# A change to a kernel

A Trainium2 kernel in raw Bass for eight cores. Each change is traced through the code before it is run; then its result is given, and at the end why.

## The inputs

From the reference program:

~~~python
kernel_name = 'mk_vit_tower_cls_d1_tok_img512_d41d87'
~~~

The reference program's inputs, by name, type and shape, before any split over the cores:

~~~text
x: float32 [16, 32, 32, 29]
cls_tok: float32 [1, 1, 512]
L0_tok_W: float32 [29, 512]
L0_attn_log_lambda: float32 [128]
L0_attn_B: float32 [128, 512]
L0_attn_C: float32 [512, 128]
L0_attn_log_dt: float32 []
L0_ffn_Wa: float32 [3, 160, 160]
L0_ffn_ba: float32 [3, 160]
L0_ffn_Ws: float32 [3, 160, 160]
L0_ffn_bs: float32 [3, 160]
~~~

## The kernel

This version passes the check below. Parts that the changes do not touch are left out, as marked.

~~~python
import math
from contextlib import ExitStack
import numpy as np
import concourse.bass as bass
from concourse import mybir
F32 = mybir.dt.float32
F32R = mybir.dt.float32r
BF16 = mybir.dt.bfloat16
I32 = mybir.dt.int32
ALU = mybir.AluOpType
ACT = mybir.ActivationFunctionType
AX = mybir.AxisListType
P = 128
# ... lines 14 to 17 left out
BLK = 32
NB = P // BLK
# ... lines 20 to 30 left out
KF = 64
MAGIC = 1.5 * 2.0 ** 23
C_IDENT, C_NTRI, C_SLOT, C_NIBW, C_HOT, C_VAR, C_ROW, C_END = np.cumsum(
    [0, P, P, SLOTS, FIELDS * NIB, NIB, 8, 1]).tolist()
F_MAIN, F_MAIN_REM, F_REM_MAIN, F_REM, F_W3, F_B3, F_END = np.cumsum([0, 2 * P, 2 * BLK, 2 * P, P, 3 * BLK, 1]).tolist()
# ... lines 36 to 42 left out
def constants(pe, batch):
    k = np.zeros((P, C_END), np.float32)
    i = np.arange(P)
    k[:, C_IDENT:C_NTRI] = np.eye(P)
    k[:, C_NTRI:C_SLOT] = -(i[:, None] >= i[None, :]).astype(np.float32)
# ... lines 48 to 51 left out
    k[:, C_VAR:C_ROW] = wide.var(axis=1).reshape(8, P).T
    k[:, C_ROW] = i < batch
    return k
def after(eng, sem, count):
    if count > 0:
        eng.wait_ge(sem, count)
def vit_layer(nc, x_rep, x_nat, bw, lam, consts, peT_in, pe, wc, cls, ffn, wf, out):
    BATCH, D = out.shape[0], out.shape[2]
    TOK = out.shape[1] - 1
    NS = P
    F = x_nat.shape[1]
    GT = GROUP
    TPG = GT // P
    TILES = TOK // P
    G = BATCH * TOK // GT
# ... lines 67 to 73 stand in the diff
    def tile0(g):
        return TPG * ((g - 1) // BATCH)
    def h_index(g, c):
        return c if g == 1 else 1 + TPG * (g - 1) + c
    more = []
# ... lines 79 to 84 left out
    with ctx:
        def sb(name, shape, dt=F32):
            return ctx.enter_context(nc.sbuf_tensor(name, shape, dt))
        def sem(name):
            return ctx.enter_context(nc.semaphore(name))
        BW = sb("BW", [P, DC, RG])
        W4T = sb("W4T", [P, DC, NB, BLK])
        lam_sb = sb("lam_sb", [P, 2 + NS + TILES])
        t_col = lam_sb[:, 2 + NS:]
        log_decay = sb("log_decay", [P, 2 + NS])
        k_sb = sb("k_sb", [P, C_END])
        ident = k_sb[:, C_IDENT:C_NTRI]
        slot_no, hot = k_sb[:, C_SLOT:C_NIBW], k_sb[:, C_HOT:C_VAR]
        nib_w = k_sb[:, C_NIBW:C_HOT]
        var_pe = k_sb[:, C_VAR:C_ROW]
        row_mask = k_sb[:, C_ROW:C_END]
        ntri_bf = sb("ntri_bf", [P, P], BF16)
        ones_bf = sb("ones_bf", [P, P], BF16)
        mean_ones = sb("mean_ones", [P, P])
        ones5 = sb("ones5", [P, TPG + 1])
        peT = sb("peT", [P, TILES, DC, P])
        pe_sb = sb("pe_sb", [P, TILES, D])
        BW2 = sb("BW2", [P, DC, RG])
        pe_u = sb("pe_u", [P, TILES, RG])
# ... lines 109 to 115 stand in the diff
        ratio = sb("ratio", [P, TOK])
        weight = sb("weight", [P, TILES, NS])
        cls_sb = sb("cls_sb", [P, D + DC])
        cls_st, cls_mv, cls_ve, cls_sd = (sb(n, [P, w]) for n, w in (("cls_st", 6), ("cls_mv", 2), ("cls_ve", 1), ("cls_sd", 1)))
        root_of_one = sb("root_of_one", [P, 1])
        cls_r = sb("cls_r", [P, 4])
        clsT = sb("clsT", [P, DC])
        carry_cls = sb("carry_cls", [P, 1])
        stateT_cls = sb("stateT_cls", [P, P])
        ffn_sb = sb("ffn_sb", [P, F_END])
        w2_main = ffn_sb[:, F_MAIN:F_MAIN_REM].rearrange("p (m k) -> p m k", m=2)
        w2_main_rem = ffn_sb[:, F_MAIN_REM:F_REM_MAIN].rearrange("p (m k) -> p m k", m=2)
        w2_rem_main = ffn_sb[:, F_REM_MAIN:F_REM].rearrange("p (m k) -> p m k", m=2)
        w2_rem = ffn_sb[:, F_REM:F_W3]
        w3 = ffn_sb[:, F_W3:F_B3].rearrange("p (k r) -> p k r", k=3)
        b3 = ffn_sb[0:3 * BLK, F_B3:F_END]
        wf_sb = sb("wf_sb", [KF, 8, P])
        w_feat = sb("w_feat", [KF, 8, P], F32R)
        xr = sb("xr", [P, G, GT])
        xT = sb("xT", [P, G, GT], F32R)
# ... lines 136 to 139 left out
        state_in = sb("state_in", [P, 2, TPG, NS])
# ... lines 141 to 168 left out
        y3 = sb("y3", [3 * BLK, SLOTS])
        y3m = sb("y3m", [SLOTS, 3, 3, 2])
        res, res_up, res_int = sb("res", [SLOTS, 3]), sb("res_up", [SLOTS, 2]), sb("res_int", [SLOTS, 2])
        delta = sb("delta", [SLOTS, DELTA + 1], BF16)
        bank = [ctx.enter_context(nc.psum_tensor(f"bank{n}", [P, 512], F32)) for n in range(8)]
        ps_scan = bank[2]
        ps_h = bank[3:5]
# ... lines 176 to 189 stand in the diff
            sem(n) for n in ("cls_step", "cls_root", "clsT_ready", "cls_state", "cls_ready"))
        pe_proj, pe_copied = sem("pe_proj"), sem("pe_copied")
        w_hi, w_split, wf_hi, wf_split, rows_zeroed, bf_ready = (
            sem(n) for n in ("w_hi", "w_split", "wf_hi", "wf_split", "rows_zeroed", "bf_ready"))
        first_hi, first_split, x_hi, x_split, u_ready, w_doubled = (
            sem(n) for n in ("first_hi", "first_split", "x_hi", "x_split", "u_ready", "w_doubled"))
        var_summed, var_shifted, ve1_ready, sd1_ready = (sem(n) for n in ("var_summed", "var_shifted", "ve1_ready", "sd1_ready"))
        root1 = [sem(f"root1_{n}") for n in range(4)]
        state_scaled, state_turned, stateT_ready = (sem(n) for n in ("state_scaled", "state_turned", "stateT_ready"))
        h_ready, h_added, h_centre, h_squared, ve2_ready, sd2_ready, scale_done, o_scaled = (
            sem(n) for n in ("h_ready", "h_added", "h_centre", "h_squared", "ve2_ready", "sd2_ready", "scale_done", "o_scaled"))
        root2 = [sem(f"root2_{n}") for n in range(4)]
        thr_step, thr_ready, marks_done, row_masked, both_done, masks_done, active_done, sum_done = (
            sem(n) for n in ("thr_step", "thr_ready", "marks_done", "row_masked", "both_done", "masks_done", "active_done", "sum_done"))
        hits_done, max_done, nib_done, op_step, op_done, op_hi, op_split, feat_done, rows_ready = (
            sem(n) for n in ("hits_done", "max_done", "nib_done", "op_step", "op_done", "op_hi", "op_split", "feat_done", "rows_ready"))
        slots_ready, slot_done, over_step, over_ready = (
            sem(n) for n in ("slots_ready", "slot_done", "over_step", "over_ready"))
        sel_ready, gather_ready, selT_ready, gather_copied, selT_copied = (
            sem(n) for n in ("sel_ready", "gather_ready", "selT_ready", "gather_copied", "selT_copied"))
        l1_ready, l1_rem_ready, relu1, relu1_rem, l2_ready, relu2 = (
            sem(n) for n in ("l1_ready", "l1_rem_ready", "relu1", "relu1_rem", "l2_ready", "relu2"))
        y3_parts, y3_biased, y3_ready = (sem(n) for n in ("y3_parts", "y3_biased", "y3_ready"))
        y3_masked, res_done, res_rounded, res_back, delta_ready, spread_ready, o_done = (
            sem(n) for n in ("y3_masked", "res_done", "res_rounded", "res_back", "delta_ready", "spread_ready", "o_done"))
        o_stored, o_restored = sem("o_stored"), sem("o_restored")
        block = ctx.enter_context(nc.Block())
# ... lines 217 to 223 stand in the diff
            first = 1 + P * tile0(g)
            return out[(g - 1) % BATCH, first:first + GT, :].rearrange("(c p) d -> p c d", p=P)
        @block.sync
        def _(sp):
            def load_x(part, groups):
                a, b = groups
                sp.dma_start(xr[:, a:b, :], x_rep[:, a * GT:b * GT].rearrange("p (g n) -> p g n", n=GT)
# ... lines 231 to 259 stand in the diff
                sp.dma_start(rows_of(g), o_sb[:, h_index(g, 0):h_index(g, TPG), :]).then_inc(o_stored, 16)
                if g == 1:
                    sp.dma_start(out[:, 0, :], o_sb[0:BATCH, TPG, :]).then_inc(o_stored, 16)
            sp.wait_ge(o_scaled, G)
            mine = slice(h_index(G, 0), h_index(G, TPG))
            for cols in (slice(0, OUT_LO), slice(RES_END, D)):
                sp.dma_start(rows_of(G)[:, :, cols], o_sb[:, mine, cols]).then_inc(o_stored, 16)
            sp.wait_ge(o_done, G)
            sp.dma_start(rows_of(G)[:, :, OUT_LO:RES_END], o_sb[:, mine, OUT_LO:RES_END]).then_inc(o_stored, 16)
            sp.wait_ge(o_stored, 16 * STORES)
            sp.wait_ge(over_ready, 1)
            again = sp.value_load(over_flag[0:1, 0:1], min_val=0, max_val=1)
            with sp.If(again > 0):
                sp.wait_ge(o_done, PASSES)
                for g in range(1, G + 1):
                    sp.dma_start(rows_of(g)[:, :, OUT_LO:RES_END],
                                 o_sb[:, h_index(g, 0):h_index(g, TPG), OUT_LO:RES_END]).then_inc(o_restored, 16)
                sp.dma_start(out[:, 0, :], o_sb[0:BATCH, TPG, :]).then_inc(o_restored, 16)
                sp.wait_ge(o_restored, 16 * (G + 1))
            sp.nop()
        @block.gpsimd
        def _(pool):
            g_ = nc.gpsimd
# ... lines 283 to 291 stand in the diff
                pool.wait_ge(ld_xr[min(g - 1, 2)], 16)
                g_.tensor_scalar(xT[:, g - 1, :], xr[:, g - 1, :], 1.0, None, ALU.mult).then_inc(x_hi, 1)
                pool.wait_ge(x_hi, g - 1)
                g_.tensor_tensor(xT[64:P, g - 1, :], xr[64:P, g - 1, :], xT[64:P, g - 1, :].bitcast(F32), ALU.subtract
                                 ).then_inc(x_split, 1)
                pool.wait_ge(x_split, g - 1)
            split_x(2)
            pool.wait_ge(ld_k, 16)
            g_.tensor_copy(ntri_bf[:, :], k_sb[:, C_NTRI:C_SLOT]).then_inc(bf_ready, 1)
            pool.wait_ge(bf_ready, 1)
            pool.wait_ge(wf_hi, 1)
            r = slice(BLK, KF)
            g_.tensor_tensor(w_feat[r, :, :], wf_sb[r, :, :], w_feat[r, :, :].bitcast(F32), ALU.subtract).then_inc(wf_split, 1)
            pool.wait_ge(wf_split, 1)
            for g in range(1, G + 1):
                if g + 2 <= G:
                    split_x(g + 2)
                nt, T, mine = tiles(g), slice(0, tiles(g)), own(g)
                pool.wait_ge(root2[3], g)
                g_.tensor_scalar(out_scale[:, mine], rs2[:, 3, T], 1.0, None, ALU.add)
                g_.tensor_tensor(out_bias[:, mine], h_neg[:, mine], rs2[:, 3, T], ALU.mult).then_inc(scale_done, 1)
                g_.tensor_tensor(op_c[:, T, :], h1[:, mine, X_OP:X_OP + 2], h_neg[:, mine].unsqueeze(2).to_broadcast([P, nt, 2]), ALU.add
                                 ).then_inc(op_step, 1)
                pool.wait_ge(op_step, g)
                g_.tensor_tensor(op_y[:, T, :], op_c[:, T, :], rs2[:, 3, T].unsqueeze(2).to_broadcast([P, nt, 2]), ALU.mult
# ... lines 317 to 319 left out
                g_.tensor_copy(feat[:, T, 4:8:2], op_y[:, T, :]).then_inc(op_hi, 1)
                pool.wait_ge(op_hi, g)
                g_.tensor_tensor(feat[:, T, 5:8:2], op_y[:, T, :], feat[:, T, 4:8:2].bitcast(F32), ALU.subtract).then_inc(op_split, 1)
                if g < G:
# ... lines 324 to 326 left out
                    for c in range(nt):
                        ins = g_.tensor_scalar(sel[:, g % 2, c, :], slot_no, slot_of[:, h_index(g, c):h_index(g, c) + 1], None, ALU.is_equal)
                    ins.then_inc(sel_ready, 1)
        @block.scalar
        def _(act):
            a = nc.scalar
            act.wait_ge(ld_lam, 16)
# ... lines 334 to 346 stand in the diff
            def sqrt1(g):
                act.wait_ge(ve1_ready, g)
                a.activation(sd1[:, :], ve1[:, :], ACT.Sqrt).then_inc(sd1_ready, 1)
            def sqrt2(g):
                act.wait_ge(ve2_ready, g)
                a.activation(sd2[:, 0:tiles(g)], ve2[:, 0:tiles(g)], ACT.Sqrt).then_inc(sd2_ready, 1)
            def square(g, c):
                i = h_index(g, c)
                act.wait_ge(h_added, i + 1)
                a.activation(o_sb[:, i, :], h1[:, i, :], ACT.Square, bias=h_sum[:, i:i + 1], scale=-float(D), accum_out=h_sq[:, i:i + 1]
# ... lines 357 to 364 left out
            def copy_gather(n, g):
                act.wait_ge(gather_ready, n)
                a.copy(featT[:, :], ps_c[0:KF, P:P + SLOTS])
                if tiles(g) > TPG:
                    after(act, spread_ready, n - 1)
                    a.copy(selT[:, TPG, :], ps_c[0:SLOTS, 3 * P:4 * P])
                after(act, y3_masked, n - 1)
                a.copy(slot_mask[:, :], ps_c[0:SLOTS, 2 * P:2 * P + 2]).then_inc(gather_copied, 1)
# ... lines 373 to 377 left out
            def copy_selT(n):
                act.wait_ge(selT_ready, n)
                after(act, spread_ready, n - 1)
                a.copy(selT[:, 0:TPG, :], ps_sel[0:SLOTS, :].rearrange("p (c t) -> p c t", t=P)).then_inc(selT_copied, 1)
            def hidden2(n):
                act.wait_ge(l2_ready, n)
                after(act, y3_parts, n - 1)
                a.activation(hid2[:, :, :], ps_hid[:, 0:3, :], ACT.Relu).then_inc(relu2, 1)
            def bias_y3(n):
                act.wait_ge(ld_ffn, 16)
# ... lines 388 to 404 stand in the diff
                g, e = s + 1, s + 2
                if s == 0:
                    square(g, 0)
# ... lines 408 to 416 stand in the diff
                elif s < G - 1:
                    square(g, 0)
                    sqrt1(e)
                    square(g, 1)
                    copy_gather(s, s)
# ... lines 422 to 429 left out
                elif s == G - 1:
# ... lines 431 to 453 left out
                    copy_selT(n)
                    hidden2(n)
                    bias_y3(n)
            act.nop()
        @block.vector
# ... lines 459 to 464 stand in the diff
            v.tensor_scalar(log_decay[:, :], lam_sb[:, 0:2 + NS], lam_sb[:, 1:2], -1.0, ALU.mult, ALU.mult).then_inc(ld_step, 1)
            v.tensor_scalar(rate[:, :], lam_sb[:, 0:1], lam_sb[:, 1:2], 0.0, ALU.mult, ALU.max).then_inc(ld_step, 1)
            dve.wait_ge(ld_step, 2)
            v.tensor_scalar(log_decay[:, :], log_decay[:, :], 0.0, None, ALU.min).then_inc(ld_step, 1)
            def clip(n):
                for c in range(TPG * n, TPG * (n + 1)):
                    ins = v.tensor_scalar(weight[:, c, :], log_decay[:, 2:2 + NS], t_col[:, c:c + 1], -30.0, ALU.mult, ALU.max)
                ins.then_inc(clip_done, 1)
            def clip_turned(n):
                cols = slice(GT * n, GT * (n + 1))
                v.tensor_scalar(ratio[:, cols], t_row[:, cols], log_decay[:, 0:1], 30.0, ALU.mult, ALU.add).then_inc(room_left, 1)
                dve.wait_ge(room_left, n + 1)
# ... lines 477 to 503 stand in the diff
                dve.wait_ge(cls_step, 1)
                v.bn_aggr(cls_mv[:, :], cls_st[:, :]).then_inc(cls_step, 1)
                dve.wait_ge(cls_step, 2)
                v.tensor_scalar(clsT[:, :], cls_sb[:, D:D + DC], cls_mv[:, 0:1], None, ALU.subtract).then_inc(clsT_ready, 1)
                v.tensor_scalar(cls_ve[:, :], cls_mv[:, 1:2], EPS, None, ALU.add).then_inc(cls_step, 1)
            def cls_norm(k):
# ... lines 510 to 512 left out
                elif k == 1:
                    dve.wait_ge(cls_step, 4)
                    v.tensor_tensor(cls_r[:, 1:2], cls_r[:, 0:1], cls_r[:, 0:1], ALU.mult).then_inc(cls_step, 1)
                elif k == 2:
                    dve.wait_ge(cls_step, 5)
                    v.scalar_tensor_tensor(cls_r[:, 2:3], cls_r[:, 1:2], -0.5, cls_ve[:, :], ALU.mult, ALU.mult).then_inc(cls_step, 1)
                else:
                    dve.wait_ge(cls_step, 6)
                    v.scalar_tensor_tensor(cls_r[:, 3:4], cls_r[:, 2:3], 1.5, cls_r[:, 0:1], ALU.add, ALU.mult).then_inc(cls_step, 1)
            def cls_carry():
                dve.wait_ge(cls_step, 7)
                dve.wait_ge(cls_state, 1)
                v.tensor_tensor(carry_cls[:, :], bank[7][:, 0:1], cls_r[:, 3:4], ALU.mult).then_inc(cls_step, 1)
                dve.wait_ge(cls_step, 8)
                v.tensor_copy(stateT_cls[:, :], carry_cls[:, 0:1].to_broadcast([P, P])).then_inc(cls_ready, 1)
            def u_var(g):
                dve.wait_ge(u_ready, g)
                dve.wait_ge(ld_xn[min(g - 1, 2)], 16)
                for c in range(TPG):
                    ins = v.scalar_tensor_tensor(q_prod[:, c, :], u_tile(c)[:, NS:NS + F], 1.0 / D, x_in[:, g - 1, c, :],
                                                 ALU.mult, ALU.mult, accum_out=q_sum[:, c:c + 1])
                ins.then_inc(var_summed, 1)
            def u_var_pe(g):
                t0 = tile0(g)
                dve.wait_ge(var_summed, g)
                v.tensor_tensor(ve1[:, :], q_sum[:, :], var_pe[:, t0:t0 + TPG], ALU.add).then_inc(var_shifted, 1)
            def u_var_eps(g):
                dve.wait_ge(var_shifted, g)
                v.tensor_scalar(ve1[:, :], ve1[:, :], 0.0, EPS, ALU.max, ALU.add).then_inc(ve1_ready, 1)
            def newton(k, sems, n, t, sd, ve, nt):
# ... lines 543 to 546 left out
                elif k == 1:
                    ins = v.tensor_tensor(t[:, 1, 0:nt], t[:, 0, 0:nt], t[:, 0, 0:nt], ALU.mult)
                elif k == 2:
                    ins = v.scalar_tensor_tensor(t[:, 2, 0:nt], t[:, 1, 0:nt], -0.5, ve, ALU.mult, ALU.mult)
                else:
                    ins = v.scalar_tensor_tensor(t[:, 3, 0:nt], t[:, 2, 0:nt], 1.5, t[:, 0, 0:nt], ALU.add, ALU.mult)
# ... lines 553 to 563 left out
            def u_scale(g, c):
# ... lines 565 to 567 left out
                ins = v.scalar_tensor_tensor(state_in[:, g % 2, c, :], u_tile(c)[:, 0:NS], rs1[:, 3, c:c + 1],
                                             weight[:, tile0(g) + c, :], ALU.mult, ALU.mult)
                ins.then_inc(state_scaled, 1)
            def recur(g, part):
                cols = slice(part * GT // 2, (part + 1) * GT // 2)
# ... lines 573 to 577 left out
                elif tile0(g):
# ... lines 579 to 584 left out
                v.tensor_tensor_scan(stateT[:, g % 2, cols], ratio[:, first + cols.start:first + cols.stop], ps_scan[:, cols],
                                     start, ALU.mult, ALU.add).then_inc(stateT_ready, 1)
            def h_add(g, c):
                i = h_index(g, c)
                dve.wait_ge(h_ready, i + 1)
                base = pe_sb[:, tile0(g) + c, :] if c < TPG else cls_sb[:, 0:D]
                if c < TPG:
                    dve.wait_ge(ld_pe[(tile0(g) + c) // 2], 16)
                v.scalar_tensor_tensor(h1[:, i, :], ps_h[i % 2][:, :], 1.0, base, ALU.mult, ALU.add,
                                       accum_out=h_sum[:, i:i + 1]).then_inc(h_added, 1)
            def h_eps(g):
                dve.wait_ge(h_squared, h_index(g, tiles(g) - 1) + 1)
                v.tensor_scalar(ve2[:, 0:tiles(g)], h_sq[:, own(g)], 1.0 / D ** 3, EPS, ALU.mult, ALU.add).then_inc(ve2_ready, 1)
                v.tensor_scalar(h_neg[:, own(g)], h_sum[:, own(g)], -1.0 / D, None, ALU.mult).then_inc(h_centre, 1)
            def h_norm(g):
                T, mine = slice(0, tiles(g)), own(g)
                dve.wait_ge(root2[3], g)
                dve.wait_ge(h_centre, g)
                v.scalar_tensor_tensor(thr[:, T], ve2[:, T], HALF, rs2[:, 3, T], ALU.mult, ALU.mult).then_inc(thr_step, 1)
                dve.wait_ge(thr_step, g)
                v.tensor_tensor(thr[:, T], thr[:, T], h_neg[:, mine], ALU.subtract).then_inc(thr_ready, 1)
            def mark_active(g):
                nt, T, mine = tiles(g), slice(0, tiles(g)), own(g)
                dve.wait_ge(thr_ready, g)
                v.tensor_tensor(marks[:, T, :], h1[:, mine, 0:3], thr[:, T].unsqueeze(2).to_broadcast([P, nt, 3]), ALU.is_gt
                                ).then_inc(marks_done, 1)
                for c in range(nt):
                    ins = v.scalar_tensor_tensor(first_hit[:, c, :], h1[:, h_index(g, c), ALU_LO:ALU_LO + FIELDS * NIB],
                                                 thr[:, c:c + 1], nib_w, ALU.is_gt, ALU.mult)
                    if c == 0:
                        dve.wait_ge(marks_done, g)
                        if nt > TPG:
                            v.tensor_tensor(marks[:, TPG, :], marks[:, TPG, :], row_mask.to_broadcast([P, 3]), ALU.mult
                                            ).then_inc(row_masked, 1)
                            dve.wait_ge(row_masked, 1)
                        v.tensor_tensor(both[:, T, :], marks[:, T, 1:3], marks[:, T, 0:1].to_broadcast([P, nt, 2]), ALU.mult
                                        ).then_inc(both_done, 1)
                    elif c == 1:
# ... lines 623 to 625 left out
                    elif c == 2:
                        dve.wait_ge(masks_done, g)
                        after(dve, slots_ready, g - 1)
                        v.tensor_tensor(active[:, T], masks[:, mine, 0].bitcast(F32), masks[:, mine, 1].bitcast(F32), ALU.add
# ... lines 630 to 632 left out
                v.tensor_tensor_scan(active_sum[:, T], ones5[:, T], active[:, T], 0.0, ALU.mult, ALU.add).then_inc(sum_done, 1)
            def features(g, k):
                nt, T, mine = tiles(g), slice(0, tiles(g)), own(g)
                if k == 0:
                    dve.wait_ge(hits_done, g)
                    v.reduce_max(hit_max[:, T, :], first_hit[:, T, :].rearrange("p c (f k) -> p c f k", f=FIELDS), axis=AX.X
                                 ).then_inc(max_done, 1)
                elif k == 1:
                    dve.wait_ge(max_done, g)
                    v.tensor_scalar(hit_pos[:, T, :], hit_max[:, T, :], -1.0, float(NIB), ALU.mult, ALU.add).then_inc(nib_done, 1)
                elif k == 2:
                    dve.wait_ge(nib_done, g)
                    v.scalar_tensor_tensor(feat[:, T, 0:4], hit_max[:, T, :], 0.0, hit_pos[:, T, :], ALU.is_gt, ALU.mult
                                           ).then_inc(feat_done, 1)
                else:
# ... lines 648 to 650 left out
                    for m in range(2):
                        ins = v.tensor_tensor(
                            feat_rows[:, mine, 0:KF].rearrange("p c (d f) -> p c d f", d=2)[:, :, :, NFEAT * m:NFEAT * (m + 1)],
                            feat[:, T, :].bitcast(F32).unsqueeze(2).to_broadcast([P, nt, 2, NFEAT]),
                            masks[:, mine, m:m + 1].bitcast(F32).unsqueeze(3).to_broadcast([P, nt, 2, NFEAT]), ALU.mult)
                    ins.then_inc(rows_ready, 1)
            def number_slots(g):
                nt, T = tiles(g), slice(0, tiles(g))
                dve.wait_ge(slots_ready, g)
                v.scalar_tensor_tensor(slot_of[:, own(g)], active[:, T], SLOT_BASE, ps_sel[:, 0:nt], ALU.mult, ALU.add
                                       ).then_inc(slot_done, 1)
                v.tensor_scalar(over[:, g - 1:g], ps_sel[:, 8:9], float(SLOTS), None, ALU.is_gt).then_inc(over_step, 1)
# ... lines 663 to 670 left out
            def result(n, k):
                if k == 0:
                    dve.wait_ge(y3_ready, n)
                    dve.wait_ge(gather_copied, n)
                    v.tensor_tensor(y3m[:, :, :, :].rearrange("p o k m -> p k o m"),
                                    ps_c[0:SLOTS, 0:3 * BLK].rearrange("p (k r) -> p k r", k=3)[:, :, 0:6].rearrange("p k (o m) -> p k o m", m=2),
                                    slot_mask[:, :].unsqueeze(1).unsqueeze(1).to_broadcast([SLOTS, 3, 3, 2]), ALU.mult).then_inc(y3_masked, 1)
                elif k == 1:
                    dve.wait_ge(y3_masked, n)
                    v.reduce_sum(res[:, :], y3m[:, :, :, :].rearrange("p o k m -> p o (k m)"), axis=AX.X).then_inc(res_done, 1)
                elif k == 2:
                    dve.wait_ge(res_done, n)
                    v.tensor_scalar(res_up[:, :], res[:, 0:2], 0.0, MAGIC, ALU.max, ALU.add).then_inc(res_rounded, 1)
                elif k == 3:
                    dve.wait_ge(res_rounded, n)
                    v.tensor_scalar(res_int[:, :], res_up[:, :], -MAGIC, float(NIB - 1), ALU.add, ALU.min).then_inc(res_back, 1)
                    after(dve, spread_ready, n - 1)
                    v.tensor_scalar(delta[:, 2 * NIB:DELTA], res[:, 2:3], HALF, HALF, ALU.is_gt, ALU.mult)
                else:
                    dve.wait_ge(res_back, n)
                    v.tensor_tensor(delta[:, 0:2 * NIB].rearrange("p (o k) -> p o k", o=2),
                                    hot[0:SLOTS, :].unsqueeze(1).to_broadcast([SLOTS, 2, NIB]),
                                    res_int[:, :].unsqueeze(2).to_broadcast([SLOTS, 2, NIB]), ALU.is_equal).then_inc(delta_ready, 1)
            def add_result(n, g):
                nt = tiles(g)
                dve.wait_ge(spread_ready, n)
                dve.wait_ge(o_scaled, g)
                cols = o_sb[:, own(g), OUT_LO:OUT_LO + DELTA]
                v.scalar_tensor_tensor(cols, ps_c[:, 0:nt * DELTA].rearrange("p (c k) -> p c k", k=DELTA), 2.0, cols,
                                       ALU.mult, ALU.add).then_inc(o_done, 1)
            cls_mean()
# ... lines 702 to 709 stand in the diff
            u_var_eps(1)
            for k in range(4):
                newton1(k, 1)
                cls_norm(k)
            dve.wait_ge(weight_ready, 1)
            u_scale(1, 0)
            cls_carry()
# ... lines 717 to 723 stand in the diff
            h_add(1, 0)
            h_add(1, 1)
            u_var(2)
            u_var_pe(2)
            u_var_eps(2)
            for s in range(G + 1):
# ... lines 730 to 761 left out
                elif s < G - 1:
# ... lines 763 to 800 left out
                elif s == G - 1:
# ... lines 802 to 832 left out
                if g == G:
                    dve.wait_ge(over_step, G)
                    v.reduce_max(over_any[:, :], over[:, :], axis=AX.X).then_inc(over_step, 1)
# ... lines 836 to 839 left out
            with dve.If(again > 0):
                dve.wait_ge(o_stored, 16 * STORES)
                for n, g, j in more:
                    v.tensor_scalar(slot_more[:, 0:tiles(g)], slot_of[:, own(g)], float(-SLOTS * j), None, ALU.add
# ... lines 844 to 849 left out
            v.memset(over_any[:, :], 0.0)
        @block.tensor
        def _(pe_):
            t = nc.tensor
            pe_.wait_ge(ones_ready, 1)
# ... lines 855 to 867 stand in the diff
                ins.then_inc(pe_proj, 1)
# ... lines 869 to 877 stand in the diff
                pe_.wait_ge(pe_copied, tile0(g) + c + 1)
                t.matmul(u_tile(c), ident, pe_u[:, tile0(g) + c, :], start=True, stop=False)
                ins = t.matmul(u_tile(c), xT[:, g - 1, c * P:(c + 1) * P], r_x[:, :], start=False, stop=True)
                if c == TPG - 1:
                    ins.then_inc(u_ready, 1)
            def scan(g):
                after(pe_, stateT_ready, 2 * (g - 1))
                for c in range(TPG):
                    pe_.wait_ge(state_scaled, TPG * (g - 1) + c + 1)
                    t.transpose(ps_scan[:, c * P:(c + 1) * P], state_in[:, g % 2, c, :], ident).then_inc(state_turned, 1)
            def hidden(g, c):
                i = h_index(g, c)
                if c < TPG:
                    pe_.wait_ge(stateT_ready, 2 * (g - 1) + 2 * c // TPG + 1)
                after(pe_, h_added, i - 1)
                if c < TPG:
                    t.matmul(ps_h[i % 2][:, :], xT[:, g - 1, c * P:(c + 1) * P], w_x[:, :], start=True, stop=False)
                    t.matmul(ps_h[i % 2][:, :], stateT[:, g % 2, c * P:(c + 1) * P], CT, start=False, stop=True
                             ).then_inc(h_ready, 1)
                else:
                    pe_.wait_ge(cls_ready, 1)
                    t.matmul(ps_h[i % 2][:, :], stateT_cls[:, :], CT, start=True, stop=True).then_inc(h_ready, 1)
            def keep_busy(n):
                pe_.wait_ge(h_added, h_index(G, TPG) - 1)
                for _ in range(n):
                    t.matmul(ps_h[h_index(G, TPG) % 2][:, :], xT[:, G - 1, 0:P], w_x[:, :], start=True, stop=True)
# ... lines 904 to 911 left out
            def gather(n, g):
# ... lines 913 to 919 left out
                if nt > TPG:
                    t.transpose(ps_c[0:SLOTS, 3 * P:4 * P], sel[:, n % 2, TPG, :].bitcast(F32), ident)
# ... lines 922 to 925 left out
            def turn_selection(n, g):
                after(pe_, selT_copied, n - 1)
                for c in range(TPG):
                    ins = t.transpose(ps_sel[0:SLOTS, c * P:(c + 1) * P], sel[:, n % 2, c, :].bitcast(F32), ident)
# ... lines 930 to 937 left out
            def layer2(n):
# ... lines 939 to 950 left out
                for k in range(4):
                    ins = t.matmul(ps_hid[BLK * k:BLK * (k + 1), 2, :], w2_main_rem[:, k % 2, :], hid1[:, k, :],
                                   start=False, stop=True)
                ins.then_inc(l2_ready, 1)
            def layer3(n):
                pe_.wait_ge(relu2, n)
                for k in range(3):
                    ins = t.matmul(ps_c[BLK * k:BLK * (k + 1), 0:SLOTS], w3[:, k, :], hid2[:, k, :], start=True, stop=True)
                ins.then_inc(y3_parts, 1)
            def turn_result(n):
                pe_.wait_ge(y3_biased, n)
                t.transpose(ps_c[0:SLOTS, 0:3 * BLK], y3[:, :], ident[0:3 * BLK, 0:3 * BLK]).then_inc(y3_ready, 1)
            def spread(n, g):
                pe_.wait_ge(delta_ready, n)
                pe_.wait_ge(selT_copied, n)
# ... lines 966 to 991 stand in the diff
            hidden(1, 1)
            embed(2, 2)
            embed(2, 3)
            hidden(1, 2)
            hidden(1, 3)
            for s in range(G + 1):
                g, e = s + 1, s + 2
                if s == 1:
                    pe_.wait_ge(wf_split, 1)
                    pe_.wait_ge(wf_hi, 1)
# ... lines 1002 to 1011 stand in the diff
                    hidden(e, 1)
                    hidden(e, 2)
                    hidden(e, 3)
                elif s < G - 1:
                    gather(s, s)
# ... lines 1017 to 1020 left out
                    hidden(e, 0)
                    layer3(s)
                    if e < G:
                        for c in range(TPG):
                            embed(e + 1, c)
                    count(g)
                    turn_result(s)
                    hidden(e, 1)
                    hidden(e, 2)
                    spread(s, s)
                    hidden(e, 3)
                elif s == G - 1:
# ... lines 1033 to 1063 left out
def ffn_layout(Wa, ba, Ws, bs):
    pipes = ((Wa, ba), (Ws, bs))
    w = np.zeros((P, F_END), np.float32)
    wf = np.zeros((2, BLK, 8, P), np.float32)
    main, main_rem = np.zeros((P, 2, P), np.float32), np.zeros((P, 2, BLK), np.float32)
    rem_main, rem = np.zeros((P, 2, P), np.float32), np.zeros((P, P), np.float32)
    w3 = np.zeros((P, 3, BLK), np.float32)
    for m, (wm, bm) in enumerate(pipes):
        main[:, m, :] = wm[1, 0:P, 0:P].T
        main_rem[:, m, :] = wm[1, P:, 0:P].T
        for q in range(2):
            k = 2 * q + m
            r = slice(BLK * k, BLK * (k + 1))
            rem_main[r, q, :] = wm[1, 0:P, P:].T
            rem[r, r] = wm[1, P:, P:].T
            for chunk, cols, rows in ((k, slice(0, P), slice(0, P)), (4, r, slice(P, P + BLK))):
                for d in range(2):
                    f = wf[d, NFEAT * m:NFEAT * (m + 1), chunk, cols]
# ... lines 1082 to 1085 left out
            for d in range(2):
                wf[d, NFEAT * m + 8, 5 + q, :] = bm[1, 0:P]
                wf[d, NFEAT * m + 8, 7, r] = bm[1, P:]
        for o, row, q in ((0, RESULT, 0), (1, RESULT, 1), (2, RESULT + 1, 1)):
            r = slice(BLK * (2 * q + m), BLK * (2 * q + m + 1))
# ... lines 1091 to 1095 left out
    return w, wf.reshape(2 * BLK, 8, P)
def kernel(x, cls_tok, L0_tok_W, L0_attn_log_lambda, L0_attn_B, L0_attn_C, L0_attn_log_dt,
# ... lines 1098 to 1104 left out
    W, B, C = np.asarray(L0_tok_W), np.asarray(L0_attn_B), np.asarray(L0_attn_C)
    cls_row = np.asarray(cls_tok).reshape(-1)
    D, NS = W.shape[1], B.shape[0]
    DC = D // P
    def chunks(a):
        return a.T.reshape(DC, P, -1).transpose(1, 0, 2)
    W_pad = np.zeros((BLK, D), np.float32)
    W_pad[:feats] = W
    lam = np.zeros((P, 2 + NS + tok // P), np.float32)
    lam[:, 0] = np.asarray(L0_attn_log_lambda)
    lam[:, 1] = np.asarray(L0_attn_log_dt)
    lam[:, 2:2 + NS] = np.asarray(L0_attn_log_lambda)[None, :]
    lam[:, 2 + NS:] = 1 + np.arange(tok).reshape(-1, P).T
    pe = position_table(tok, D)
    pe_centred = (pe.astype(np.float64) - pe.astype(np.float64).mean(axis=1, keepdims=True)).astype(np.float32)
    ffn, wf = ffn_layout(*(np.asarray(a) for a in (L0_ffn_Wa, L0_ffn_ba, L0_ffn_Ws, L0_ffn_bs)))
    shared = {
        "bw": np.concatenate([chunks(B), chunks(W_pad)], axis=2),
        "lam": lam,
        "consts": constants(pe, share),
        "peT": pe_centred.reshape(tok // P, P, DC, P).transpose(3, 0, 2, 1),
        "pe": pe,
        "wc": np.concatenate([np.tile(W_pad, (NB, 1)), C.T], axis=1),
        "cls": np.concatenate([np.tile(cls_row[None, :], (P, 1)), cls_row.reshape(DC, P).T], axis=1),
        "ffn": ffn,
        "wf": wf,
# ... lines 1131 to 1133 left out
    for c in range(CORES):
        x_nat = x[c * share:(c + 1) * share].reshape(share, -1, GROUP, feats).transpose(1, 0, 2, 3)
        x_nat = np.ascontiguousarray(x_nat).reshape(share * tok, feats)
        x_pad = np.zeros((BLK, share * tok), np.float32)
        x_pad[:feats] = x_nat.T
        maps.append(dict(x_rep=np.tile(x_pad, (NB, 1)), x_nat=x_nat, **shared))
    names = ("x_rep", "x_nat", "bw", "lam", "consts", "peT", "pe", "wc", "cls", "ffn", "wf")
# ... lines 1141 to 1144 left out
    return np.concatenate([r.results[c]["out"] for c in range(CORES)], axis=0)
~~~

## The check

Each version is built for the chip and then run in the instruction-level simulator with its race detector on. The run must end, and the outputs must be finite and agree with the reference within bounds. A version can fail by a data race, a semaphore race, a deadlock, NaN or inf, wrong values, a read of memory that it has not written, or a refusal by the build. The simulator fills memory that was never written with NaN and refuses most reads of bytes that still belong to an earlier tile.

## Change 1, to the kernel above

~~~diff
--- before.py
+++ after.py
@@ -67,7 +67,7 @@
     HALVES = TILES // TPG
     DC = D // P
     RG = NS + BLK
-    WARM, WARM_MORE = 7, 3
+    WARM, WARM_MORE, WARM_ON = 7, 3, 14
     assert D == 512 and F <= BLK - 1 and TILES == 2 * TPG
     def tiles(g):
         return TPG + 1 if g == 1 else TPG
@@ -109,7 +109,8 @@
         wc_sb = sb("wc_sb", [P, 2 * D])
         W4, CT = wc_sb[:, 0:D], wc_sb[:, D:2 * D]
         w_x = sb("w_x", [P, D], F32R)
-        w_mean = sb("w_mean", [P, BLK])
+        col_mean = sb("col_mean", [P, RG])
+        lo_rows = sb("lo_rows", [P, 1])
         r_x = sb("r_x", [P, RG], F32R)
         rate = sb("rate", [P, 1])
         t_row = sb("t_row", [P, TOK])
@@ -176,14 +177,14 @@
         ps_hid = bank[5][:, 0:4 * SLOTS].rearrange("p (k n) -> p k n", k=4)
         ps_c = bank[6]
         ps_sel = bank[7]
-        ld_bw, ld_lam, ld_k, ld_wc, ld_cls, ld_ffn, ld_wf = (
-            sem(n) for n in ("ld_bw", "ld_lam", "ld_k", "ld_wc", "ld_cls", "ld_ffn", "ld_wf"))
-        ld_peT = [sem(f"ld_peT{n}") for n in range(TILES // 2)]
+        ld_bw, ld_lam, ld_ident, ld_k, ld_wc, ld_cls, ld_ffn, ld_wf = (
+            sem(n) for n in ("ld_bw", "ld_lam", "ld_ident", "ld_k", "ld_wc", "ld_cls", "ld_ffn", "ld_wf"))
+        peT_turned, peT_copied = sem("peT_turned"), sem("peT_copied")
         ld_pe = [sem(f"ld_pe{n}") for n in range(TILES // 2)]
         ld_xr = [sem(f"ld_xr{n}") for n in range(3)]
         ld_xn = [sem(f"ld_xn{n}") for n in range(3)]
-        ones_ready, w_mean_ready, w_mean_sum, w_centred, r_ready, r_part, r_split = (
-            sem(n) for n in ("ones_ready", "w_mean_ready", "w_mean_sum", "w_centred", "r_ready", "r_part", "r_split"))
+        ones_ready, mean_ready, mean_copied, w_centred, b_centred, r_ready, r_part, r_split = (
+            sem(n) for n in ("ones_ready", "mean_ready", "mean_copied", "w_centred", "b_centred", "r_ready", "r_part", "r_split"))
         lam_exp, ld_step, clip_done, decay_exp, weight_ready, t_ready, room_left = (
             sem(n) for n in ("lam_exp", "ld_step", "clip_done", "decay_exp", "weight_ready", "t_ready", "room_left"))
         cls_step, cls_root, clsT_ready, cls_state, cls_ready = (
@@ -217,7 +218,9 @@
         def u_tile(c):
             return bank[0][:, c * RG:(c + 1) * RG] if c < TPG - 1 else bank[1][:, 0:RG]
         def ps_pe(k):
-            return bank[(3 if k < TPG else 5) + k % 2][:, 0:RG]
+            return (bank[3 + k % 2] if k < TPG else bank[5])[:, 0:RG]
+        def ps_turn(k):
+            return bank[7] if (k % 2 == 0) == (k >= TPG) else bank[2 if k < TPG else 6]
         def own(g):
             return slice(h_index(g, 0), h_index(g, 0) + tiles(g))
         def rows_of(g):
@@ -231,29 +234,24 @@
                              ).then_inc(ld_xr[part], 16)
                 sp.dma_start(x_in[:, a:b, :, :],
                              x_nat[a * GT:b * GT, :].rearrange("(g c p) f -> p g c f", p=P, c=TPG)).then_inc(ld_xn[part], 16)
-            def load_peT(n):
-                sp.dma_start(peT[:, 2 * n:2 * n + 2, :, :], peT_in[:, 2 * n:2 * n + 2, :, :]).then_inc(ld_peT[n], 16)
             def load_pe(n):
                 sp.dma_start(pe_sb[:, 2 * n:2 * n + 2, :],
                              pe[2 * P * n:2 * P * (n + 1), :].rearrange("(c p) d -> p c d", p=P)).then_inc(ld_pe[n], 16)
             sp.dma_start(lam_sb[:, :], lam).then_inc(ld_lam, 16)
             sp.dma_start(BW[:, :, :], bw).then_inc(ld_bw, 16)
-            load_peT(0)
+            sp.dma_start(k_sb[:, C_IDENT:C_NTRI], consts[:, C_IDENT:C_NTRI]).then_inc(ld_ident, 16)
+            load_pe(0)
             sp.dma_start(xr[:, 0, :], x_rep[:, 0:GT]).then_inc(ld_xr[0], 16)
-            load_peT(1)
-            sp.dma_start(k_sb[:, :], consts).then_inc(ld_k, 16)
+            load_pe(1)
+            sp.dma_start(k_sb[:, C_NTRI:C_END], consts[:, C_NTRI:C_END]).then_inc(ld_k, 16)
             sp.dma_start(x_in[:, 0, :, :], x_nat[0:GT, :].rearrange("(c p) f -> p c f", p=P)).then_inc(ld_xn[0], 16)
             sp.dma_start(cls_sb[:, :], cls).then_inc(ld_cls, 16)
             sp.dma_start(wc_sb[:, :], wc).then_inc(ld_wc, 16)
-            load_pe(0)
             load_x(1, (1, 2))
-            load_peT(2)
-            load_pe(1)
-            sp.dma_start(wf_sb[:, :, :], wf).then_inc(ld_wf, 16)
-            load_peT(3)
-            sp.dma_start(ffn_sb[:, :], ffn).then_inc(ld_ffn, 16)
             load_pe(2)
             load_pe(3)
+            sp.dma_start(wf_sb[:, :, :], wf).then_inc(ld_wf, 16)
+            sp.dma_start(ffn_sb[:, :], ffn).then_inc(ld_ffn, 16)
             load_x(2, (2, G))
             for g in range(1, G):
                 sp.wait_ge(o_done, g)
@@ -283,9 +281,11 @@
             g_.iota(t_row[:, :], pattern=[[1, TOK]], base=0, channel_multiplier=0,
                     allow_small_or_imprecise_dtypes=True).then_inc(t_ready, 1)
             g_.memset(ones_bf[:, :], 1.0)
-            pool.wait_ge(ld_bw, 16)
-            g_.tensor_copy(BW2[:, :, 0:NS], BW[:, :, 0:NS])
-            g_.tensor_scalar(BW2[:, :, NS:RG], BW[:, :, NS:RG], 2.0, None, ALU.mult).then_inc(w_doubled, 1)
+            pool.wait_ge(mean_copied, 1)
+            g_.tensor_tensor(BW2[:, :, 0:NS], BW[:, :, 0:NS], col_mean[:, 0:NS].unsqueeze(1).to_broadcast([P, DC, NS]), ALU.subtract
+                             ).then_inc(b_centred, 1)
+            pool.wait_ge(w_centred, 1)
+            g_.tensor_scalar(BW2[:, :, NS:RG], W4T[:, :, 0, :], 2.0, None, ALU.mult).then_inc(w_doubled, 1)
             g_.memset(feat_rows[:, :, :].bitcast(F32), 0.0).then_inc(rows_zeroed, 1)
             pool.wait_ge(rows_zeroed, 1)
             def split_x(g):
@@ -334,13 +334,14 @@
             a.activation(lam_sb[:, 0:2 + NS], lam_sb[:, 0:2 + NS], ACT.Exp).then_inc(lam_exp, 1)
             for n in range(HALVES):
                 mine = slice(TPG * n, TPG * (n + 1))
-                act.wait_ge(clip_done, 2 * n + 1)
+                act.wait_ge(clip_done, n + 1)
                 a.activation(weight[:, mine, :], weight[:, mine, :], ACT.Exp).then_inc(decay_exp, 1)
-                act.wait_ge(clip_done, 2 * n + 2)
+            for n in range(HALVES):
+                act.wait_ge(clip_done, HALVES + n + 1)
                 a.activation(ratio[:, GT * n:GT * (n + 1)], ratio[:, GT * n:GT * (n + 1)], ACT.Exp, scale=-1.0).then_inc(decay_exp, 1)
-                if n == 0:
-                    act.wait_ge(ld_xr[0], 16)
-                    a.copy(xT[:, 0, :], xr[:, 0, :]).then_inc(first_hi, 1)
+            def copy_turned(k):
+                act.wait_ge(peT_turned, k + 1)
+                a.copy(peT[:, k, :, :], ps_turn(k)[:, :].rearrange("p (c t) -> p c t", c=DC)).then_inc(peT_copied, 1)
             def copy_pe(k):
                 act.wait_ge(pe_proj, k + 1)
                 a.copy(pe_u[:, k, :], ps_pe(k)).then_inc(pe_copied, 1)
@@ -388,17 +389,21 @@
                 act.wait_ge(y3_parts, n)
                 after(act, y3_ready, n - 1)
                 a.activation(y3[:, :], ps_c[0:3 * BLK, 0:SLOTS], ACT.Identity, bias=b3).then_inc(y3_biased, 1)
+            copy_turned(0)
+            act.wait_ge(ld_xr[0], 16)
+            a.copy(xT[:, 0, :], xr[:, 0, :]).then_inc(first_hi, 1)
+            copy_turned(1)
             copy_pe(0)
+            copy_turned(2)
             copy_pe(1)
+            copy_turned(3)
+            copy_pe(2)
+            copy_pe(3)
             act.wait_ge(ones_ready, 1)
             a.activation(root_of_one[:, :], mean_ones[:, 0:1], ACT.Sqrt)
-            copy_pe(2)
             act.wait_ge(cls_step, 3)
             a.activation(cls_sd[:, :], cls_ve[:, :], ACT.Sqrt).then_inc(cls_root, 1)
-            copy_pe(3)
             sqrt1(1)
-            for k in range(TPG, TPG + 2):
-                copy_pe(k)
             act.wait_ge(ld_wf, 16)
             a.copy(w_feat[:, :, :], wf_sb[:, :, :]).then_inc(wf_hi, 1)
             for s in range(G + 1):
@@ -408,9 +413,15 @@
                     sqrt1(e)
                     square(g, 1)
                     square(g, 2)
+                    copy_turned(TPG)
                     square(g, 3)
+                    copy_turned(TPG + 1)
+                    copy_pe(TPG)
                     square(g, TPG)
                     sqrt2(g)
+                    copy_turned(TPG + 2)
+                    copy_pe(TPG + 1)
+                    copy_turned(TPG + 3)
                     copy_pe(TPG + 2)
                     copy_pe(TPG + 3)
                     scale_out(g, range(tiles(g)))
@@ -459,6 +470,8 @@
         def _(dve):
             v = nc.vector
             v.memset(mean_ones[:, :], 1.0 / D).then_inc(ones_ready, 1)
+            for q in range(NB):
+                v.memset(lo_rows[BLK * q:BLK * (q + 1), :], -float(q % 2))
             v.memset(ones5[:, :], 1.0)
             v.memset(feat[:, :, NFEAT - 1:NFEAT].bitcast(F32), 1.0)
             dve.wait_ge(lam_exp, 1)
@@ -477,27 +490,24 @@
                 v.tensor_scalar(ratio[:, cols], ratio[:, cols], rate[:, 0:1], 0.0, ALU.min, ALU.max).then_inc(clip_done, 1)
             dve.wait_ge(ld_step, 3)
             clip(0)
-            dve.wait_ge(w_mean_ready, 1)
-            v.reduce_sum(w_mean[:, :], bank[6][:, 0:DC * BLK].rearrange("p (c f) -> p f c", c=DC), axis=AX.X).then_inc(w_mean_sum, 1)
-            dve.wait_ge(w_mean_sum, 1)
-            v.tensor_tensor(W4T[:, :, :, :], BW[:, :, NS:RG].unsqueeze(2).to_broadcast([P, DC, NB, BLK]),
-                            w_mean[:, :].unsqueeze(1).unsqueeze(1).to_broadcast([P, DC, NB, BLK]), ALU.subtract
-                            ).then_inc(w_centred, 1)
+            clip(1)
             dve.wait_ge(t_ready, 1)
             clip_turned(0)
-            clip(1)
+            dve.wait_ge(mean_ready, 1)
+            v.tensor_copy(col_mean[:, :], bank[6][:, 0:RG]).then_inc(mean_copied, 1)
+            dve.wait_ge(mean_copied, 1)
+            v.tensor_tensor(W4T[:, :, :, :], BW[:, :, NS:RG].unsqueeze(2).to_broadcast([P, DC, NB, BLK]),
+                            col_mean[:, NS:RG].unsqueeze(1).unsqueeze(1).to_broadcast([P, DC, NB, BLK]), ALU.subtract
+                            ).then_inc(w_centred, 1)
             clip_turned(1)
+            dve.wait_ge(decay_exp, 2)
+            v.tensor_scalar(weight[:, :, :], weight[:, :, :], 1e6, 1.0, ALU.mult, ALU.min).then_inc(weight_ready, 1)
             dve.wait_ge(first_hi, 1)
             v.tensor_tensor(xT[64:P, 0, :], xr[64:P, 0, :], xT[64:P, 0, :].bitcast(F32), ALU.subtract).then_inc(first_split, 1)
-            dve.wait_ge(decay_exp, 1)
-            v.tensor_scalar(weight[:, 0:TPG, :], weight[:, 0:TPG, :], 1e6, 1.0, ALU.mult, ALU.min).then_inc(weight_ready, 1)
             dve.wait_ge(r_ready, 1)
             v.tensor_copy(r_x[:, :], bank[5][:, 0:RG]).then_inc(r_part, 1)
             dve.wait_ge(r_part, 1)
-            for r in (slice(BLK, 2 * BLK), slice(3 * BLK, P)):
-                v.tensor_tensor(r_x[r, :], bank[5][r, 0:RG], r_x[r, :].bitcast(F32), ALU.subtract).then_inc(r_split, 1)
-            dve.wait_ge(decay_exp, 3)
-            v.tensor_scalar(weight[:, TPG:TILES, :], weight[:, TPG:TILES, :], 1e6, 1.0, ALU.mult, ALU.min).then_inc(weight_ready, 1)
+            v.scalar_tensor_tensor(r_x[:, :], r_x[:, :].bitcast(F32), lo_rows[:, 0:1], bank[5][:, 0:RG], ALU.mult, ALU.add).then_inc(r_split, 1)
             def cls_mean():
                 dve.wait_ge(ld_cls, 16)
                 v.bn_stats(cls_st[:, :], cls_sb[:, 0:D]).then_inc(cls_step, 1)
@@ -702,8 +712,7 @@
             dve.wait_ge(ld_wc, 16)
             v.tensor_copy(w_x[:, :], W4).then_inc(w_hi, 1)
             dve.wait_ge(w_hi, 1)
-            for r in (slice(BLK, 2 * BLK), slice(3 * BLK, P)):
-                v.tensor_tensor(w_x[r, :], W4[r, :], w_x[r, :].bitcast(F32), ALU.subtract).then_inc(w_split, 1)
+            v.scalar_tensor_tensor(w_x[:, :], w_x[:, :].bitcast(F32), lo_rows[:, 0:1], W4, ALU.mult, ALU.add).then_inc(w_split, 1)
             dve.wait_ge(ld_k, 16)
             u_var(1)
             u_var_pe(1)
@@ -717,7 +726,6 @@
             for c in range(1, TPG):
                 u_scale(1, c)
             dve.wait_ge(decay_exp, 4)
-            dve.wait_ge(weight_ready, 2)
             dve.wait_ge(cls_ready, 1)
             recur(1, 0)
             recur(1, 1)
@@ -855,13 +863,26 @@
             for _ in range(WARM):
                 t.matmul(bank[7][:, 0:P], mean_ones[:, :], mean_ones[:, :], start=True, stop=True)
             pe_.wait_ge(ld_bw, 16)
-            t.matmul(bank[6][:, 0:DC * BLK], mean_ones[:, :], BW[:, :, NS:RG], start=True, stop=True).then_inc(w_mean_ready, 1)
+            for c in range(DC):
+                ins = t.matmul(bank[6][:, 0:RG], mean_ones[:, :], BW[:, c, :], start=(c == 0), stop=(c == DC - 1))
+            ins.then_inc(mean_ready, 1)
             for _ in range(WARM_MORE):
                 t.matmul(bank[7][:, 0:P], mean_ones[:, :], mean_ones[:, :], start=True, stop=True)
+            def turn_pe(k):
+                pe_.wait_ge(ld_ident, 16)
+                pe_.wait_ge(ld_pe[k // 2], 16)
+                if k % TPG >= 2:
+                    pe_.wait_ge(peT_copied, k - 1)
+                for c in range(DC):
+                    ins = t.transpose(ps_turn(k)[:, c * P:(c + 1) * P], pe_sb[:, k, c * P:(c + 1) * P], ident)
+                ins.then_inc(peT_turned, 1)
             def project_pe(k):
                 pe_.wait_ge(w_doubled, 1)
-                pe_.wait_ge(ld_peT[k // 2], 16)
-                if k % TPG >= 2:
+                pe_.wait_ge(b_centred, 1)
+                pe_.wait_ge(peT_copied, k + 1)
+                if k > TPG:
+                    pe_.wait_ge(pe_copied, k)
+                elif k % TPG >= 2:
                     pe_.wait_ge(pe_copied, k - 1)
                 for c in range(DC):
                     ins = t.matmul(ps_pe(k), peT[:, k, c, :], BW2[:, c, :], start=(c == 0), stop=(c == DC - 1))
@@ -869,9 +890,9 @@
             def embed(g, c):
                 if c == 0:
                     if g == 1:
-                        pe_.wait_ge(ld_k, 16)
+                        pe_.wait_ge(ld_ident, 16)
                         pe_.wait_ge(first_split, 1)
-                        pe_.wait_ge(r_split, 2)
+                        pe_.wait_ge(r_split, 1)
                     else:
                         pe_.wait_ge(x_split, g - 1)
                         pe_.wait_ge(state_scaled, TPG * (g - 1))
@@ -966,26 +987,31 @@
                 for c in range(tiles(g)):
                     ins = t.matmul(ps_c[:, c * DELTA:(c + 1) * DELTA], selT[:, c, :], delta[:, 0:DELTA], start=True, stop=True)
                 ins.then_inc(spread_ready, 1)
+            turn_pe(0)
             pe_.wait_ge(w_centred, 1)
             for c in range(DC):
                 ins = t.matmul(bank[5][:, 0:RG], W4T[:, c, :, :].rearrange("p n f -> p (n f)"), BW[:, c, :],
                                start=(c == 0), stop=(c == DC - 1))
             ins.then_inc(r_ready, 1)
+            turn_pe(1)
             project_pe(0)
+            turn_pe(2)
             project_pe(1)
-            for c in range(2):
-                embed(1, c)
-                project_pe(2 + c)
+            turn_pe(3)
+            embed(1, 0)
+            project_pe(2)
+            embed(1, 1)
+            project_pe(3)
             embed(1, 2)
             embed(1, 3)
             pe_.wait_ge(clsT_ready, 1)
             for c in range(DC):
                 ins = t.matmul(bank[7][:, 0:1], BW[:, c, 0:NS], clsT[:, c:c + 1], start=(c == 0), stop=(c == DC - 1))
             ins.then_inc(cls_state, 1)
-            project_pe(TPG)
-            project_pe(TPG + 1)
+            for _ in range(WARM_ON):
+                t.matmul(bank[6][:, 0:P], mean_ones[:, :], mean_ones[:, :], start=True, stop=True)
             scan(1)
-            pe_.wait_ge(w_split, 2)
+            pe_.wait_ge(w_split, 1)
             embed(2, 0)
             embed(2, 1)
             hidden(1, 0)
@@ -1002,10 +1028,16 @@
                     pe_.wait_ge(ld_ffn, 16)
                 if s == 0:
                     hidden(g, TPG)
+                    turn_pe(TPG)
+                    turn_pe(TPG + 1)
                     scan(e)
+                    project_pe(TPG)
+                    turn_pe(TPG + 2)
+                    hidden(e, 0)
+                    project_pe(TPG + 1)
+                    turn_pe(TPG + 3)
                     project_pe(TPG + 2)
                     project_pe(TPG + 3)
-                    hidden(e, 0)
                     for c in range(TPG):
                         embed(e + 1, c)
                     count(g)
~~~

### Trace

1. Hunks, in order.
- Constants: adds WARM_ON=14.
- Buffers: w_mean goes; col_mean [P,RG] and lo_rows [P,1] come.
- Semaphores: four ld_peT and two w_mean ones go; ld_ident, peT_turned, peT_copied, mean_ready, mean_copied, b_centred come, so the count is unchanged.
- Banks: ps_pe(k>=4) becomes bank 5; ps_turn is new.
- SP: peT loads go, ident is loaded separately, pe loads move earlier.
- Pool: BW2 is built from centred B and centred W.
- ACT: exp order changes; copy_turned is added; xT copy moves; copy_pe is reordered, also in s==0.
- DVE: lo_rows memsets; clip order; col_mean; one weight scaling; r_x and w_x splits become one instruction each.
- PE: mean over four chunks, turn_pe, new project_pe waits, WARM_ON, new s==0 order.

2. Banks by hand. `bank[7] if (k % 2 == 0) == (k >= TPG) else bank[2 if k < TPG else 6]` gives k=0..7: 2,7,2,7,7,6,7,6. ps_pe gives 3,4,3,4,5,5,5,5. Each turn writes four 128-column blocks, one full 2 KiB bank.

3. Does a turn overwrite an uncopied one? turn_pe(2) waits peT_copied 1 and turn_pe(3) waits 2; turn_pe(6) waits 5 and turn_pe(7) waits 6. Each is exactly the copy of k-2 in the same bank. The k=4 and k=5 turns wait on none, but project_pe(3) waited peT_copied 4, so bank 7's turn 3 is out.

4. Bank 7's other users. WARM and WARM_MORE are earlier PE writes, and the Trainium skill's PSUM page has matmul writes landing in issue order. The cls_state matmul follows project_pe(3), hence copy 3. DVE's `carry_cls` read must precede turn_pe(4): `hidden(g, TPG)` comes first on PE and holds `pe_.wait_ge(cls_ready, 1)`, which the carry's successor raises after waiting cls_step 8. ps_sel is written by count(g) only after project_pe(7), which waited peT_copied 8.

5. Bank 6. DVE's copy to col_mean raises mean_copied, DVE waits for it, then raises w_centred; PE waits w_centred before WARM_ON. WARM_ON has no reader and turn_pe(5) follows it on PE. turn 7 is drained before the project_pe(7) matmuls, so later ps_c writes are ordered.

6. Bank 5. r is read by DVE up to r_split; embed(1,0) waits `r_split, 1`. So project_pe(4), with no pe_copied wait of its own, is safe. k=5: `pe_copied, 5`; k=7: `pe_copied, 7`; each waits for the immediately preceding copy. Copy 7 is before any later gather copy on ACT, a strict FIFO, and the first layer needs featT from that copy; its printed waits are left out.

7. Banks 2, 3, 4. project_pe(2) waits peT_copied 3 before scan(1) uses bank 2. embed(1,3) waits pe_copied 4 before hidden(1,0) uses bank 3. hidden(2,0), i=5, uses bank 4 with h_added 4, covering i=3.

8. Startup cycle? DVE does clip(0), clip(1), clip_turned(0): clip_done 3. It waits mean_ready, which needs only ld_bw and ones_ready on PE. It then does W4T and clip_turned(1): 4. ACT's exps wait 1,2,3,4, then copy_turned(0) needs turn_pe(0), which precedes PE's w_centred wait and uses only DMA. first_hi follows, which DVE awaits afterwards. PE: r, turn 1, project 0 (Pool's b_centred and w_doubled, from mean_copied and w_centred), turn 2, project 1, turn 3, embed, project 2, embed, project 3. ACT: turned 1, pe 0, turned 2, pe 1, turned 3, pe 2, pe 3. Each ACT step finds its producer earlier on PE; no cycle. Pool raises t_ready before its first new wait.

9. Exp counts. decay_exp is now weight 0, weight 1, ratio 0, ratio 1. `decay_exp, 2` covers both weight halves, and recur follows `decay_exp, 4`. The dropped `weight_ready, 2` is covered by one scaling of all tiles.

10. lo_rows. Memsets at partitions 0, 32, 64, 96 give -0, -1, -0, -1. Is the pointer scalar read stale? The skill's VectorE page warns of an unguarded same-engine read. Here DVE runs many instructions between, and waits ld_step 2 raised by later DVE instructions; the queue is FIFO. `r_x*lo + bank5` yields the rounded high part in even blocks and value minus high part in odd ones, as the old two slices did. Only one tensor input is PSUM; in the w_x form both SBUF inputs start at partition 0. The waits fall from 2 to 1, matching one increment each.

11. Values. mean_ones is 1/512, so four accumulated chunks put column means on every partition. pe·(B−mean B) equals centred pe·B, and 2·centred W replaces 2·W likewise. The turned layout [d, k, chunk, t] equals the old peT layout. r still uses centred W4T against raw BW. Pool's reads touch SBUF only; BW's load reaches Pool through PE's ld_bw and mean_copied.

12. k_sb split. PE reads only ident, guarded by ld_ident; DVE and Pool keep ld_k for the other columns. pe_sb reads wait ld_pe in turn_pe and in h_add. SBUF growth is about half a KiB. The peT input is now simply unread.

13. s==0 cycle? PE: hidden(1,4), turn 4, turn 5, scan(2), project 4, turn 6, hidden(2,0), project 5, turn 7, project 6, project 7. ACT: squares, turned 4, square 3, turned 5, pe 4, square 4, sqrt2, turned 6, pe 5, turned 7, pe 6, pe 7. hidden(1,4) needs h_added 3, which needs no square. sqrt1(2) precedes every new ACT wait, so the inputs to u_scale(2,·) are free.

14. A new chain exists: square(1,4) follows pe 4, so it follows scan(2), which needs state_scaled 8. If DVE waited in h_eps(1) before u_scale(2,3), this would lock. DVE's s==0 lines are left out; nothing printed shows that order. hidden(2,0) needs recur(2,0), which needs scan(2), earlier on PE, and not pe 5 by any printed line. The question stays with the unseen DVE order.

15. Weighing: banks, counts, values and startup order all close. The riskiest new access is turn_pe(4) into bank 7 against DVE's carry, closed by `pe_.wait_ge(cls_ready, 1)`. The remaining doubt is the s==0 chain of step 14, a possible deadlock. The forecast is a pass.

Verdict before the run: it passes the check (chance of passing: 79 in 100).

### Result

The version passed the check. It also gave the right result on a Trainium2 chip.

## Why change 1 passed

A near version failed with a data race:

~~~text
RaceCondition: Single-core race (core 0)
WRITE(lo_rows) without proper synchronization with prior op WRITE(lo_rows) which is DVE instruction #2, but this WRITE is only synchronized with DVE instructions through #0.
Prior Instruction I-871 : DVE Memset out=[dt.float32@lo_rows_set:[[1, 128], [1, 1]]] mode=Const constant=0 
Current Instruction I-872 : DVE Memset out=[dt.float32@lo_rows_set+32:[[1, 32], [1, 1]]] mode=Const constant=3212836864 
~~~

From that version to this one:

~~~diff
--- before.py
+++ after.py
@@ -471,7 +471,6 @@
             v = nc.vector
             v.memset(mean_ones[:, :], 1.0 / D).then_inc(ones_ready, 1)
-            v.memset(lo_rows[:, :], 0.0)
-            for r in (slice(BLK, 2 * BLK), slice(3 * BLK, P)):
-                v.memset(lo_rows[r, :], -1.0)
+            for q in range(NB):
+                v.memset(lo_rows[BLK * q:BLK * (q + 1), :], -float(q % 2))
             v.memset(ones5[:, :], 1.0)
             v.memset(feat[:, :, NFEAT - 1:NFEAT].bitcast(F32), 1.0)
~~~

The place that broke in the near version is the set-up of `lo_rows`. The near version zeroed all 128 rows with `v.memset(lo_rows[:, :], 0.0)` and then rewrote two 32-row slices with -1.0, with no semaphore between. The message names that pair: I-871 fills the whole column, and I-872 writes from partition 32 with constant 3212836864, the bits of -1.0. It says the second write is synchronized with DVE only through #0, while the prior write is #2.

The rule comes from the message: two DVE writes to the same bytes need a wait or an explicit drain between them, even though both are on one engine. The Trainium skill's VectorE page calls the per-op DRAIN no data-visibility fence; its measurements are of reads after writes.

The passing loop, `v.memset(lo_rows[BLK * q:BLK * (q + 1), :], -float(q % 2))`, writes partitions 0-31, 32-63, 64-95 and 96-127 once each. No byte has two writers, so no order among the four is needed. The later read as a scalar is ordered by `dve.wait_ge(ld_step, 2)`, whose increments come from later DVE instructions. The values -0, -1, -0, -1 make even blocks the rounded part and odd blocks the remainder, as the old slices did. The near version on a chip: not run.

The trace in hindsight. The outcome was right, and step 10 reached the deciding place, but it tested only the scalar's read after the memsets. It listed four start partitions without saying that the four writes are disjoint, which is the property the near version lacked.

Step 11's path for BW holds: PE waits ld_bw and raises mean_ready, and DVE waits for that before its copy raises mean_copied, so BW is ordered for Pool.

Step 14 rested on left-out DVE lines in s==0; the pass settles that no deadlock arises there. Step 6's remark on the first layer also leaned on unprinted waits.

To carry over. When a change fills a buffer by slices on DVE, check whether any byte is written twice; overlapping writes need a wait or an explicit drain between them, while disjoint slices need none among themselves.
